# A change to a kernel

A Trainium2 kernel in Tile for eight cores. Each change is traced through the code before it is run; then its result is given, and at the end why.

## The inputs

From the reference program:

~~~python
kernel_name = 'mk_xattn_seq_d2_seqx_r2_ca45b9'
~~~

The reference program's inputs, by name, type and shape, before any split over the cores:

~~~text
x: bfloat16 [8, 512, 512]
ctx_1024: bfloat16 [8, 512, 512]
L0_xattn_Wq: bfloat16 [512, 512]
L0_xattn_Wk: bfloat16 [512, 512]
L0_xattn_Wv: bfloat16 [512, 512]
L1_xattn_gq: bfloat16 [512]
L1_xattn_bq: bfloat16 [512]
L1_xattn_gkv: bfloat16 [512]
L1_xattn_bkv: bfloat16 [512]
L1_xattn_Wq: bfloat16 [512, 512]
L1_xattn_Wkv: bfloat16 [512, 1024]
L1_xattn_Wproj: bfloat16 [512, 512]
L1_xattn_bproj: bfloat16 [512]
L1_xattn_gm: bfloat16 [512]
L1_xattn_bm: bfloat16 [512]
L1_xattn_W1: bfloat16 [512, 2048]
L1_xattn_b1: bfloat16 [2048]
L1_xattn_W2: bfloat16 [2048, 512]
L1_xattn_b2: bfloat16 [512]
~~~

## The kernel

This version passes the check below.

~~~python
import concourse.bass as bass
from concourse import mybir
from concourse.libnrt import (
    PhysicalAddress,
    get_dma_mask_from_physical,
    logical_to_physical_core_id,
)
from concourse.masks import make_identity
BF = mybir.dt.bfloat16
F32 = mybir.dt.float32
I32 = mybir.dt.int32
ACT = mybir.ActivationFunctionType
ALU = mybir.AluOpType
P = 128
D = 512
HID = 2048
SCALE = 32.0 ** -0.5
EPS = 1e-5
RS_MIN = 1e-30
RS_MAX = 1e30
GROUP = [list(range(8))]
def input_shard_spec():
    return {}
def kernel(tc, ins, outs):
    nc = tc.nc
    x, ctx = ins["x"], ins["ctx_1024"]
    w0 = [ins["L0_xattn_Wq"], ins["L0_xattn_Wk"], ins["L0_xattn_Wv"]]
    out = outs[0]
    V, S, T, G = nc.vector, nc.scalar, nc.tensor, nc.gpsimd
    with (
        tc.sbuf_pool(name="const", bufs=1) as cp,
        tc.sbuf_pool(name="work", bufs=1) as wp,
        tc.psum_pool(name="ps_s", bufs=2) as ps_s,
        tc.psum_pool(name="ps_a", bufs=2) as ps_a,
        tc.psum_pool(name="ps_g", bufs=2) as ps_g,
    ):
        ctx0 = cp.tile([P, 4, D], BF, tag="A", name="ctx0")
        c0v = ctx[0].rearrange("(t p) d -> p t d", p=P)
        for t in range(2):
            S.dma_start(ctx0[:, t], c0v[:, t])
        for t in range(2, 4):
            nc.sync.dma_start(ctx0[:, t], c0v[:, t])
        pid = nc.sync.partition_id()
        hf = pid % 2
        g0 = pid // 2
        S.preload_act_table_set("natural_log_exp_and_others")
        w0t = cp.tile([P, 3, D], BF, name="w0t")
        x0h = cp.tile([P, 2, D], BF, name="x0h")
        for i in (1, 0):
            nc.sync.dma_start(w0t[:, i, :], w0[i][bass.ds(g0 * P, P), :])
        nc.sync.dma_start(x0h[:], x[0, bass.ds(hf * 256, 256), :].rearrange("(t p) d -> p t d", p=P))
        nc.sync.dma_start(w0t[:, 2, :], w0[2][bass.ds(g0 * P, P), :])
        yc = cp.tile([P, 4, D], BF, tag="C", name="yc")
        nc.sync.dma_start(yc[:], ctx[bass.ds(pid, 1), :, :].rearrange("a (t p) d -> p (a t) d", p=P))
        wkv = cp.tile([P, 4, 2 * D], BF, name="wkv")
        nc.sync.dma_start(wkv[:], ins["L1_xattn_Wkv"].rearrange("(k p) c -> p k c", p=P))
        xo = cp.tile([P, 4, D], BF, name="xo")
        nc.sync.dma_start(xo[:], x[bass.ds(pid, 1), :, :].rearrange("a (t p) d -> p (a t) d", p=P))
        wq = cp.tile([P, 4, D], BF, name="wq")
        nc.sync.dma_start(wq[:], ins["L1_xattn_Wq"].rearrange("(k p) c -> p k c", p=P))
        wpr = cp.tile([P, 4, D], BF, name="wpr")
        w1 = cp.tile([P, 4, HID], BF, name="w1")
        w2 = cp.tile([P, 16, D], BF, name="w2")
        ident = cp.tile([P, P], BF, name="ident")
        make_identity(nc, ident[:])
        vecs_kv = cp.tile([8, P], BF, name="vecs_kv")
        vecs = cp.tile([32, P], BF, name="vecs")
        order = ["gkv", "bkv", "gq", "bq", "gm", "bm", "b1"]
        for i, n in enumerate(order):
            v = ins["L1_xattn_" + n]
            r = v.shape[0] // P
            dst = vecs_kv[4 * i:4 * i + r, :] if i < 2 else vecs[4 * i - 8:4 * i - 8 + r, :]
            G.dma_start(dst, v.rearrange("(r p) -> r p", p=P))
        bprb = cp.tile([P, D], BF, name="bprb")
        G.dma_start(bprb[:], ins["L1_xattn_bproj"][None, :].to_broadcast([P, D]))
        b2b = cp.tile([P, D], BF, name="b2b")
        G.dma_start(b2b[:], ins["L1_xattn_b2"][None, :].to_broadcast([P, D]))
        epsc = cp.tile([P, 1], F32, name="epsc")
        V.memset(epsc[:], EPS)
        warm = cp.tile([P, D], BF, name="warm")
        V.memset(warm[:], 0.0)
        pw = ps_g.tile([P, D], F32, tag="g", name="pw")
        for i in range(5):
            T.matmul(pw[:], warm[:, 0:P], warm[:], start=True, stop=True)
        v0 = cp.tile([P, 4, 4, 33], BF, name="v0")
        V.memset(v0[:, :, :, 32:33], 1.0)
        v1 = cp.tile([P, 4, 16, 33], BF, name="v1")
        V.memset(v1[:, :, :, 32:33], 1.0)
        cols = cp.tile([P, 40], F32, name="cols")
        ones = cp.tile([P, 1], BF, name="ones")
        V.memset(ones[:], 1.0)
        def col(n, k):
            i = order.index(n) * 4 + k
            return cols[:, i:i + 1]
        def transposes(pt, src, nt, k):
            for t in range(nt):
                T.transpose(pt[:, t, :], src[:, t, k * P:(k + 1) * P], ident[:])
        class Unit:
            def __init__(self, kT, qT, vaug, hbase, dst, oT, rs, nm):
                self.kT, self.qT, self.vaug, self.hbase, self.dst, self.oT, self.nm = kT, qT, vaug, hbase, dst, oT, nm
                self.rs = rs
                self.pbs = {}
                self.av = None
            def scores(self, hp, kp):
                s = ps_s.tile([P, 2, 2, 256], F32, tag="s", name="s" + self.nm)
                for k2 in range(2):
                    kc = kp * 2 + k2
                    for j in range(2):
                        r = 32 * (hp * 2 + j)
                        T.matmul(s[:, j, k2, :], self.kT[r:r + 32, kc * P:(kc + 1) * P], self.qT[r:r + 32, :],
                                 start=True, stop=True, tile_position=(r, 0))
                pb = wp.tile([P, 2, 2, 256], BF, tag="p", name="p" + self.nm, bufs=6)
                S.activation(pb[:], s[:], ACT.Exp, scale=SCALE)
                self.pbs[hp, kp] = pb
            def values(self, hp):
                if self.av is None:
                    self.av = ps_a.tile([P, 2, 4, 33], F32, tag="av", name="av" + self.nm)
                for j in range(2):
                    h = hp * 2 + j
                    for qc in range(2):
                        for kc in range(4):
                            T.matmul(self.av[:, qc, h, :], self.pbs[hp, kc // 2][:, j, kc % 2, qc * P:(qc + 1) * P],
                                     self.vaug[:, kc, self.hbase + h, :], start=kc == 0, stop=kc == 3)
            def normalize(self):
                av = self.av
                rs = self.rs.rearrange("p (q h o) -> p q h o", q=2, o=1)
                V.reciprocal(rs, av[:, :, :, 32:33])
                V.tensor_tensor(self.dst.rearrange("p q (h d) -> p q h d", d=32), av[:, :, :, 0:32],
                                rs.to_broadcast([P, 2, 4, 32]), ALU.mult)
            def to_oT(self):
                pt = ps_a.tile([P, 2, P], BF, tag="av", name="pto")
                transposes(pt, self.dst, 2, 0)
                V.tensor_copy(self.oT, pt[:].rearrange("p t q -> p (t q)"))
        class Norm:
            def __init__(self, n):
                self.n = n
                self.st = wp.tile([P, n, 6], F32, tag="lnst%d" % n, name="st", bufs=2)
                self.mv = wp.tile([P, n, 2], F32, tag="lnmv%d" % n, name="mv", bufs=2)
                self.rstd = wp.tile([P, n], F32, tag="lnrs%d" % n, name="rstd", bufs=2)
            def stats(self, i, src):
                V.bn_stats(self.st[:, i, :], src)
                V.bn_aggr(self.mv[:, i, :], self.st[:, i, :])
            def finish(self, act=False):
                n = self.n
                if act:
                    lv = wp.tile([P, n], F32, tag="lnlv", name="lv", bufs=2)
                    S.activation(lv[:], self.mv[:, :, 1], ACT.Ln, bias=epsc[:])
                    S.activation(self.rstd[:], lv[:], ACT.Exp, scale=-0.5)
                    return
                va = wp.tile([P, n], F32, tag="lnva", name="va")
                V.tensor_scalar(va[:], self.mv[:, :, 1], EPS, None, ALU.add)
                sh = wp.tile([P, n], I32, tag="lnsh", name="sh")
                V.tensor_scalar(sh[:], va[:].bitcast(I32), 1, None, ALU.logical_shift_right)
                yv = wp.tile([P, n], F32, tag="lny", name="yv")
                V.tensor_scalar(yv[:].bitcast(I32), sh[:], -1.0, float(0x5F3759DF), ALU.mult, ALU.add)
                for it in range(3):
                    t1 = wp.tile([P, n], F32, tag="lnt1", name="t1", bufs=2)
                    V.tensor_tensor(t1[:], yv[:], yv[:], ALU.mult)
                    t2 = wp.tile([P, n], F32, tag="lnt2", name="t2", bufs=2)
                    V.scalar_tensor_tensor(t2[:], t1[:], -0.5, va[:], ALU.mult, ALU.mult)
                    ynew = self.rstd if it == 2 else wp.tile([P, n], F32, tag="lnyn", name="ynew", bufs=2)
                    V.scalar_tensor_tensor(ynew[:], t2[:], 1.5, yv[:], ALU.add, ALU.mult)
                    yv = ynew
            def finish_tile(self, i):
                lv = wp.tile([P, 1], F32, tag="lnlv1", name="lv1", bufs=2)
                S.activation(lv[:], self.mv[:, i, 1:2], ACT.Ln, bias=epsc[:])
                S.activation(self.rstd[:, i:i + 1], lv[:], ACT.Exp, scale=-0.5)
            def apply(self, i, dst, src):
                V.tensor_scalar(dst, src, self.mv[:, i, 0:1], self.rstd[:, i:i + 1], ALU.subtract, ALU.mult)
        def scale_shift(eng, dst, src, gname, bname, k):
            if eng is V:
                V.tensor_scalar(dst, src, col(gname, k), col(bname, k), ALU.mult, ALU.add)
            else:
                S.activation(dst, src, ACT.Identity, scale=col(gname, k), bias=col(bname, k))
        def to_features(k2, dst, src, half, gname, bname, nm, engs, pool=ps_g, tag="g"):
            pt = pool.tile([P, 2, 2, P], BF, tag=tag, name="ptf" + nm)
            for kk in range(2):
                for t in range(2):
                    k = 2 * k2 + kk
                    T.transpose(pt[:, kk, t, :], src[:, 2 * half + t, k * P:(k + 1) * P], ident[:])
            for kk in range(2):
                k = 2 * k2 + kk
                scale_shift(engs[kk], dst[:, k, :], pt[:, kk].rearrange("p t q -> p (t q)"), gname, bname, k)
        ET = mybir.EngineType
        manual = tc.manual_schedule(engines={ET.PE, ET.DVE, ET.Activation})
        manual.__enter__()
        ctx0T = cp.tile([P, 4, D], BF, tag="B", name="ctx0T")
        for t in range(4):
            pool, tag = ((ps_g, "g"), (ps_s, "s"))[t % 2]
            pt = pool.tile([P, 4, P], BF, tag=tag, name="pt")
            for k in range(4):
                T.transpose(pt[:, k, :], ctx0[:, t, k * P:(k + 1) * P], ident[:])
            (V.tensor_copy if t % 2 == 0 else S.copy)(ctx0T[:, :, t * P:(t + 1) * P], pt[:])
        w0T = cp.tile([P, 3, 4, P], BF, name="w0T")
        def w0_transpose(i, eng):
            pt = ps_a.tile([P, 4, P], BF, tag="av", name="ptw")
            for k in range(4):
                T.transpose(pt[:, k, :], w0t[:, i, k * P:(k + 1) * P], ident[:])
            eng(w0T[:, i], pt[:])
        w0_transpose(1, V.tensor_copy)
        w0_transpose(0, S.copy)
        x0T = cp.tile([P, 4, 256], BF, name="x0T")
        for k2 in range(2):
            pool, tag = ((ps_g, "g"), (ps_s, "s"))[k2]
            pt = pool.tile([P, 2, 2, P], BF, tag=tag, name="ptx")
            for kk in range(2):
                for t in range(2):
                    T.transpose(pt[:, kk, t, :], x0h[:, t, (2 * k2 + kk) * P:(2 * k2 + kk + 1) * P], ident[:])
            (V.tensor_copy, S.copy)[k2](x0T[:, 2 * k2:2 * k2 + 2, :], pt[:].rearrange("p k t q -> p k (t q)"))
        nkv = Norm(4)
        kT0 = cp.tile([P, D], BF, name="kT0")
        pk = ps_g.tile([P, D], F32, tag="g", name="pk")
        for k in range(4):
            T.matmul(pk[:], w0T[:, 1, k, :], ctx0T[:, k, :], start=k == 0, stop=k == 3)
        V.tensor_copy(kT0[:], pk[:])
        qT0 = cp.tile([P, 256], BF, name="qT0")
        pq = ps_g.tile([P, 256], F32, tag="g", name="pq")
        for k in range(4):
            T.matmul(pq[:], w0T[:, 0, k, :], x0T[:, k, :], start=k == 0, stop=k == 3)
        S.copy(qT0[:], pq[:])
        att = cp.tile([P, 2, P], BF, name="att")
        rs_all = cp.tile([P, 9, 8], F32, name="rs_all")
        u0 = Unit(kT0, qT0, v0, 0, att[:], None, rs_all[:, 8, :], "0")
        w0_transpose(2, V.tensor_copy)
        u0.scores(0, 0)
        u0.scores(0, 1)
        pcol = ps_a.tile([P, 8], BF, tag="av", name="pcol")
        T.transpose(pcol[:], vecs_kv[:], ident[:8, :8])
        V.tensor_copy(cols[:, 0:8], pcol[:])
        nkv.stats(0, yc[:, 0, :])
        nkv.stats(1, yc[:, 1, :])
        nkv.stats(2, yc[:, 2, :])
        pv = ps_g.tile([P, 4, P], F32, tag="g", name="pv")
        def v0_proj(kc):
            for k in range(4):
                T.matmul(pv[:, kc, :], ctx0T[:, k, kc * P:(kc + 1) * P], w0T[:, 2, k, :], start=k == 0, stop=k == 3)
        yn = cp.tile([P, 4, D], BF, tag="Dd", name="yn")
        ynT = cp.tile([P, 4, D], BF, name="ynT")
        def y_features(k, eng):
            pt = ps_g.tile([P, 4, P], BF, tag="g", name="pty")
            transposes(pt, yn, 4, k)
            scale_shift(eng, ynT[:, k, :], pt[:].rearrange("p t q -> p (t q)"), "gkv", "bkv", k)
        v0_proj(0)
        v0_proj(1)
        u0.scores(1, 0)
        v0_proj(2)
        v0_proj(3)
        V.tensor_copy(v0[:, :, :, 0:32], pv[:].rearrange("p c (h d) -> p c h d", d=32))
        nkv.stats(3, yc[:, 3, :])
        u0.scores(1, 1)
        nkv.finish(act=True)
        u0.values(0)
        for t in range(2):
            nkv.apply(t, yn[:, t, :], yc[:, t, :])
        u0.values(1)
        u0.normalize()
        for t in range(2, 4):
            nkv.apply(t, yn[:, t, :], yc[:, t, :])
        for k in range(4):
            y_features(k, (S, V)[k % 2])
        attA = cp.tile([P, 8, 256], BF, name="attA")
        with tc.collective(replica_groups=GROUP, shared_outs=[attA[:]], sems=1) as cc:
            (recv,) = cc.sems
            inc = cc.remote_dma_broadcast_einops(attA[:], att[:].rearrange("p a b -> p (a b)"), remote_sem=recv,
                                                 repeat="R p f -> S p R f")
            cc.wait_inc(recv, inc, acquire=[attA[:]])
        kT = cp.tile([P, 4, D], BF, name="kT")
        def keys(g, eng):
            pk1 = ps_g.tile([P, D], F32, tag="g", name="pk1")
            for k in range(4):
                T.matmul(pk1[:], wkv[:, k, g * P:(g + 1) * P], ynT[:, k, :], start=k == 0, stop=k == 3)
            eng(kT[:, g, :], pk1[:])
        def vals(g, eng):
            pv1 = ps_g.tile([P, 4, P], F32, tag="g", name="pv1")
            for kc in range(4):
                for k in range(4):
                    T.matmul(pv1[:, kc, :], ynT[:, k, kc * P:(kc + 1) * P], wkv[:, k, D + g * P:D + (g + 1) * P],
                             start=k == 0, stop=k == 3)
            eng(v1[:, :, 4 * g:4 * g + 4, 0:32], pv1[:].rearrange("p c (h d) -> p c h d", d=32))
        x1 = cp.tile([P, 4, D], BF, name="x1")
        xn = cp.tile([P, 4, D], BF, name="xn")
        xqT = cp.tile([P, 2, 4, 256], BF, name="xqT")
        qT = cp.tile([P, 2, 4, 256], BF, name="qT")
        av5 = attA[:].rearrange("p (g h) (q d) -> p g h q d", h=2, q=2)
        def residual(half, layer0=None, hook=None):
            n = Norm(2)
            for q in range(2):
                t = 2 * half + q
                if layer0 is None:
                    V.tensor_tensor(x1[:, t, :].rearrange("p (g d) -> p g d", g=4),
                                    xo[:, t, :].rearrange("p (g d) -> p g d", g=4),
                                    av5[:, :, half, q, :], ALU.add)
                else:
                    V.tensor_tensor(x1[:, t, :], xo[:, t, :], layer0[:, t, :], ALU.add)
                n.stats(q, x1[:, t, :])
                if hook:
                    hook(n, q)
            return n
        def queries(half, g):
            pq1 = ps_g.tile([P, 256], F32, tag="g", name="pq1")
            for k in range(4):
                T.matmul(pq1[:], wq[:, k, g * P:(g + 1) * P], xqT[:, half, k, :], start=k == 0, stop=k == 3)
            V.tensor_copy(qT[:, half, g, :], pq1[:])
        def q_features(half, k2, engs):
            to_features(k2, xqT[:, half], xn, half, "gq", "bq", "q", engs)
        keys(0, S.copy)
        nq = residual(0, hook=lambda n, q: (n.finish_tile(q), q == 0 and vals(0, S.copy)))
        keys(1, S.copy)
        pcol2 = ps_g.tile([P, 32], BF, tag="g", name="pcol2")
        T.transpose(pcol2[:], vecs[:], ident[:32, :32])
        V.tensor_copy(cols[:, 8:40], pcol2[:])
        nq.apply(0, xn[:, 0, :], x1[:, 0, :])
        nq.apply(1, xn[:, 1, :], x1[:, 1, :])
        V.tensor_copy(w1[0:1, 0, 0:1], x1[0:1, 1, 0:1])
        V.tensor_copy(w2[0:1, 0, 0:1], x1[0:1, 1, 0:1])
        V.tensor_copy(wpr[0:1, 0, 0:1], x1[0:1, 1, 0:1])
        nc.sync.dma_start(w1[:], ins["L1_xattn_W1"].rearrange("(k p) c -> p k c", p=P))
        nc.sync.dma_start(w2[:], ins["L1_xattn_W2"].rearrange("(k p) c -> p k c", p=P))
        nc.sync.dma_start(wpr[:], ins["L1_xattn_Wproj"].rearrange("(k p) c -> p k c", p=P))
        o = cp.tile([P, 4, D], BF, tag="A", name="o")
        oT = cp.tile([P, 2, 4, 256], BF, name="oT")
        x1b = cp.tile([P, 4, D], BF, name="x1b")
        x2 = cp.tile([P, 4, D], BF, tag="Dd", name="x2")
        x2b = cp.tile([P, 4, D], BF, name="x2b")
        xm = cp.tile([P, 4, D], BF, tag="B", name="xm")
        xmT = cp.tile([P, 2, 4, 256], BF, name="xmT")
        h = cp.tile([P, 2, 16, 256], BF, name="h")
        y = cp.tile([P, 4, D], BF, tag="C", name="y")
        yA = [cp.tile([P, 7, D], BF, name="yA%d" % t) for t in range(4)]
        def proj(half, q):
            t = 2 * half + q
            pp = ps_g.tile([P, D], F32, tag="g", name="pp")
            for g in range(4):
                T.matmul(pp[:], oT[:, half, g, q * P:(q + 1) * P], wpr[:, g, :], start=g == 0, stop=g == 3)
            V.tensor_tensor(x2[:, t, :], pp[:], x1b[:, t, :], ALU.add)
        def add_b2(half, eng=G):
            for t in (2 * half, 2 * half + 1):
                eng.tensor_tensor(x2b[:, t, :], x2[:, t, :], b2b[:], ALU.add)
        def m_features(half, k2):
            pool, tag = (ps_a, "av") if half and k2 else (ps_g, "g")
            to_features(k2, xmT[:, half], xm, half, "gm", "bm", "m", (V, S if half else V), pool, tag)
        def mlp1(half, c):
            if half == 0 or c % 2:
                ph = ps_g.tile([P, 256], F32, tag="g", name="ph")
            else:
                ph = ps_s.tile([P, 256], F32, tag="s", name="phb")
            for k in range(4):
                T.matmul(ph[:], w1[:, k, c * P:(c + 1) * P], xmT[:, half, k, :], start=k == 0, stop=k == 3)
            if half == 0:
                V.tensor_scalar(h[:, 0, c, :], ph[:], col("b1", c), None, ALU.add)
            else:
                S.activation(h[:, 1, c, :], ph[:], ACT.Gelu, bias=col("b1", c))
        def mlp2(half, q, c0=0, c1=D, hook=None):
            t = 2 * half + q
            py = ps_g.tile([P, D], F32, tag="g", name="py")
            for c in range(16):
                T.matmul(py[:, c0:c1], h[:, half, c, q * P:(q + 1) * P], w2[:, c, c0:c1], start=c == 0, stop=c == 15)
                if c == 9 and hook:
                    hook()
            V.tensor_tensor(y[:, t, c0:c1], py[:, c0:c1], x2b[:, t, c0:c1], ALU.add)
        ptq = [ps_g.tile([P, 2, 2, P], BF, tag="g", name="ptq0"), ps_a.tile([P, 2, 2, P], BF, tag="av", name="ptq1")]
        for t in range(2):
            for k in range(4):
                T.transpose(ptq[k // 2][:, k % 2, t, :], xn[:, t, k * P:(k + 1) * P], ident[:])
        for k in range(4):
            scale_shift((V, S)[k % 2], xqT[:, 0, k, :], ptq[k // 2][:, k % 2].rearrange("p t q -> p (t q)"),
                        "gq", "bq", k)
        queries(0, 0)
        fill = {}
        norms = {}
        def at(step, f, *a):
            fill.setdefault(step, []).append((f, a))
        def residual_q1():
            norms["q"] = residual(1)
        def norm_q1():
            n = norms["q"]
            n.finish(act=True)
            n.apply(0, xn[:, 2, :], x1[:, 2, :])
            n.apply(1, xn[:, 3, :], x1[:, 3, :])
        def add_bproj():
            for t in range(4):
                G.tensor_tensor(x1b[:, t, :], x1[:, t, :], bprb[:], ALU.add)
        def norm2_stats(half):
            norms[half] = n = Norm(2)
            for q in range(2):
                n.stats(q, x2[:, 2 * half + q, :])
        def norm2_apply(half, act=False):
            n = norms[half]
            n.finish(act=act)
            for q in range(2):
                n.apply(q, xm[:, 2 * half + q, :], x2[:, 2 * half + q, :])
        at(0, vals, 1, V.tensor_copy)
        at(1, queries, 0, 1)
        at(1, residual_q1)
        at(2, keys, 2, V.tensor_copy)
        at(4, norm_q1)
        at(4, queries, 0, 2)
        at(5, add_bproj)
        at(6, vals, 2, V.tensor_copy)
        at(8, keys, 3, V.tensor_copy)
        at(9, q_features, 1, 0, (V, V))
        at(10, queries, 0, 3)
        at(11, q_features, 1, 1, (V, V))
        at(12, vals, 3, V.tensor_copy)
        at(14, queries, 1, 0)
        at(16, queries, 1, 1)
        at(18, queries, 1, 2)
        at(20, proj, 0, 0)
        at(21, proj, 0, 1)
        at(21, norm2_stats, 0)
        at(23, norm2_apply, 0, True)
        at(23, queries, 1, 3)
        at(25, add_b2, 0)
        at(25, m_features, 0, 0)
        at(25, m_features, 0, 1)
        for c in range(8):
            at(min(26 + c, 31), mlp1, 0, c)
        units = []
        for half in range(2):
            for g in range(4):
                units.append(Unit(kT[:, g, :], qT[:, half, g, :], v1, 4 * g,
                                  o[:, 2 * half:2 * half + 2, g * P:(g + 1) * P], oT[:, half, g, :],
                                  rs_all[:, 4 * half + g, :], "1"))
        for step in range(32):
            u, r = divmod(step, 4)
            units[u].scores(r // 2, r % 2)
            if r == 3:
                units[u].values(0)
            if r == 1 and u:
                units[u - 1].values(1)
                units[u - 1].normalize()
            if r == 3 and u:
                units[u - 1].to_oT()
            for f, a in fill.get(step, []):
                f(*a)
        u = units[7]
        u.values(1)
        u.normalize()
        clip = wp.tile([P, 9, 8], F32, name="clip")
        V.tensor_scalar(clip[:], rs_all[:], RS_MIN, RS_MAX, ALU.max, ALU.min)
        same = wp.tile([P, 9, 8], F32, name="same")
        V.tensor_tensor(same[:], clip[:], rs_all[:], ALU.is_equal)
        count = wp.tile([P, 1], F32, name="count")
        V.tensor_reduce(count[:], same[:].rearrange("p a b -> p (a b)"), mybir.AxisListType.X, ALU.add)
        counts = wp.tile([P, 16], BF, name="counts")
        V.tensor_copy(counts[:], count[:].to_broadcast([P, 16]))
        counts_all = wp.tile([P, 8, 16], BF, name="counts_all")
        with tc.collective(replica_groups=GROUP, shared_outs=[counts_all[:]], sems=1) as cc:
            (recv,) = cc.sems
            inc = cc.remote_dma_broadcast_einops(counts_all[:], counts[:], remote_sem=recv, repeat="R p f -> S p R f")
            cc.wait_inc(recv, inc, acquire=[counts_all[:]])
        for c4 in range(2):
            S.activation(h[:, 0, 4 * c4:4 * c4 + 4, :], h[:, 0, 4 * c4:4 * c4 + 4, :], ACT.Gelu)
        for c in range(8, 12):
            mlp1(0, c)
        u.to_oT()
        S.activation(h[:, 0, 8:12, :], h[:, 0, 8:12, :], ACT.Gelu)
        for c in range(12, 16):
            mlp1(0, c)
        S.activation(h[:, 0, 12:16, :], h[:, 0, 12:16, :], ACT.Gelu)
        proj(1, 0)
        proj(1, 1)
        norm2_stats(1)
        norm2_apply(1)
        add_b2(1)
        def half_features():
            m_features(1, 0)
            m_features(1, 1)
        mlp2(0, 0)
        mlp2(0, 1, hook=half_features)
        for c in range(16):
            mlp1(1, c)
        for q in range(2):
            for c0, c1 in ((0, 256), (256, 512)):
                mlp2(1, q, c0, c1)
        total = ps_a.tile([1, 8], F32, tag="av", name="total")
        T.matmul(total[:], ones[:], counts_all[:, :, 0], start=True, stop=True)
        total_sum = wp.tile([1, 1], F32, name="total_sum")
        V.tensor_reduce(total_sum[:], total[:], mybir.AxisListType.X, ALU.add)
        flag = wp.tile([1, 1], I32, name="flag")
        V.tensor_scalar(flag[:], total_sum[:], float(8 * P * 72), None, ALU.is_lt)
        manual.__exit__(None, None, None)
        pieces = [(0, 0, D), (1, 0, D), (2, 0, 256), (2, 256, D), (3, 0, 256), (3, 256, D)]
        for t, a, b in pieces:
            S.dma_start(out[0, t * P:(t + 1) * P, a:b], y[:, t, a:b])
        with tc.collective(replica_groups=GROUP, shared_outs=[t[:] for t in yA], sems=len(pieces),
                           alternate_barrier_sems=True) as cc:
            for arm in tc.SwitchCoreId([ET.Pool, ET.SP], n=128):
                lg = arm.logical
                rank = lg % 8
                if rank:
                    root = logical_to_physical_core_id(lg - rank, arm.node_id_4, trn_type="TRN2")
                    pa = PhysicalAddress.from_phys(root, node_id=arm.node_id_4)
                    mask = get_dma_mask_from_physical(arm.pa.phys, root)
                    for i, (t, a, b) in enumerate(pieces):
                        cc.remote_dma(yA[t][:, rank - 1, a:b], y[:, t, a:b], remote_sem=cc.sems[i], pid=pa.pnc,
                                      routing_id=pa.rid, dma_engine_mask=mask)
                else:
                    cc.wait_entry_barrier(synchronizes=[t[:] for t in yA])
                    inc = 0
                    for r in range(1, 8):
                        src = logical_to_physical_core_id(lg + r, arm.node_id_4, trn_type="TRN2")
                        inc += bin(get_dma_mask_from_physical(src, arm.pa.phys)).count("1")
                    for i, (t, a, b) in enumerate(pieces):
                        cc.wait_inc(cc.sems[i], inc, acquire=[yA[t][:, :, a:b]])
                        nc.sync.dma_start(out[1:8, t * P:(t + 1) * P, a:b].rearrange("r p d -> p r d"),
                                          yA[t][:, :, a:b])
        def exact_attention(kTg, qTg, vaug, hbase, dst):
            for qc in range(4):
                for hp in range(2):
                    s = ps_s.tile([P, 2, D], F32, tag="s", name="fs")
                    for j in range(2):
                        r = 32 * (2 * hp + j)
                        T.matmul(s[:, j, :], qTg(r, qc), kTg[r:r + 32, :], start=True, stop=True,
                                 tile_position=(r, 0))
                    mx = wp.tile([P, 2], F32, tag="fmx", name="fmx")
                    V.tensor_reduce(mx[:], s[:], mybir.AxisListType.X, ALU.max)
                    nm = wp.tile([P, 2], F32, tag="fnm", name="fnm")
                    V.tensor_scalar(nm[:], mx[:], -SCALE, None, ALU.mult)
                    pb = wp.tile([P, 2, D], BF, tag="p", name="fp", bufs=6)
                    for j in range(2):
                        S.activation(pb[:, j, :], s[:, j, :], ACT.Exp, scale=SCALE, bias=nm[:, j:j + 1])
                    pt = ps_g.tile([P, 2, 4, P], BF, tag="g", name="fpt")
                    for j in range(2):
                        for kc in range(4):
                            T.transpose(pt[:, j, kc, :], pb[:, j, kc * P:(kc + 1) * P], ident[:])
                    pT = wp.tile([P, 2, 4, P], BF, tag="p", name="fpT", bufs=6)
                    V.tensor_copy(pT[:], pt[:])
                    av = ps_a.tile([P, 2, 33], F32, tag="av", name="fav")
                    for j in range(2):
                        for kc in range(4):
                            T.matmul(av[:, j, :], pT[:, j, kc, :], vaug[:, kc, hbase + 2 * hp + j, :],
                                     start=kc == 0, stop=kc == 3)
                    rf = wp.tile([P, 2, 1], F32, tag="frf", name="frf")
                    V.reciprocal(rf[:], av[:, :, 32:33])
                    d0 = (hbase + 2 * hp) * 32
                    V.tensor_tensor(dst[:, qc, d0:d0 + 64].rearrange("p (h d) -> p h d", d=32), av[:, :, 0:32],
                                    rf[:].to_broadcast([P, 2, 32]), ALU.mult)
        unsafe = nc.values_load(flag[0:1, 0:1], engines=(ET.PE, ET.DVE, ET.Activation, ET.SP, ET.Pool), min_val=0,
                                max_val=1)
        with tc.If(unsafe > 0, preferred_fallthrough_block=False):
            hflat = h[:].rearrange("p a c q -> p (a c q)")
            fk = hflat[:, 0:2048].rearrange("p (g n) -> p g n", g=4)
            fq = hflat[:, 2048:4096].rearrange("p (g n) -> p g n", g=4)
            fv = hflat[:, 4096:4096 + 2112].rearrange("p (c h d) -> p c h d", c=4, d=33)
            V.memset(fv[:, :, :, 32:33], 1.0)
            mT = xqT[:].rearrange("p a k q -> p (a k q)").rearrange("p (k n) -> p k n", k=4)
            tT = qT[:].rearrange("p a k q -> p (a k q)").rearrange("p (k n) -> p k n", k=4)
            wT = xmT[:].rearrange("p a k q -> p (a k q)").rearrange("p (k n) -> p k n", k=4)
            def load_transposed(dst, raw, src):
                nc.sync.dma_start(raw[:], src.rearrange("(t p) d -> p t d", p=P))
                for k in range(4):
                    pt = ps_g.tile([P, 4, P], BF, tag="g", name="flt")
                    transposes(pt, raw, 4, k)
                    V.tensor_copy(dst[:, k, :], pt[:].rearrange("p t q -> p (t q)"))
            load_transposed(mT, xn, ctx[0])
            load_transposed(tT, xm, x[0])
            for i, (src, dst) in enumerate(((tT, fq), (mT, fk), (mT, None))):
                load_transposed(wT, xn if i % 2 else xm, w0[i])
                for g in range(4):
                    pp = ps_g.tile([P, D], F32, tag="g", name="fpp")
                    for k in range(4):
                        if dst is None:
                            T.matmul(pp[:], src[:, k, g * P:(g + 1) * P], wT[:, k, :], start=k == 0, stop=k == 3)
                        else:
                            T.matmul(pp[:], wT[:, k, g * P:(g + 1) * P], src[:, k, :], start=k == 0, stop=k == 3)
                    if dst is None:
                        V.tensor_copy(fv[:, g, :, 0:32], pp[:].rearrange("p (h d) -> p h d", d=32))
                    else:
                        V.tensor_copy(dst[:, g, :], pp[:])
            for g in range(4):
                exact_attention(fk[:, g, :], lambda r, qc, g=g: fq[r:r + 32, g, qc * P:(qc + 1) * P], fv, 4 * g, o)
            for half in range(2):
                n = residual(half, o)
                n.finish()
                for q in range(2):
                    t = 2 * half + q
                    n.apply(q, xn[:, t, :], x1[:, t, :])
                    V.tensor_tensor(x1b[:, t, :], x1[:, t, :], bprb[:], ALU.add)
                for k2 in range(2):
                    q_features(half, k2, (V, V))
                for g in range(4):
                    queries(half, g)
            for g in range(4):
                exact_attention(kT[:, g, :],
                                lambda r, qc, g=g: qT[r:r + 32, qc // 2, g, (qc % 2) * P:(qc % 2 + 1) * P], v1, 4 * g, o)
            for half in range(2):
                for g in range(4):
                    pt = ps_a.tile([P, 2, P], BF, tag="av", name="fpo")
                    transposes(pt, o[:, 2 * half:2 * half + 2, :], 2, g)
                    V.tensor_copy(oT[:, half, g, :], pt[:].rearrange("p t q -> p (t q)"))
                for q in range(2):
                    proj(half, q)
                add_b2(half, V)
            for half in range(2):
                norm2_stats(half)
                norm2_apply(half)
                m_features(half, 0)
                m_features(half, 1)
                for c in range(16):
                    mlp1(half, c)
                if half == 0:
                    for c4 in range(4):
                        S.activation(h[:, 0, 4 * c4:4 * c4 + 4, :], h[:, 0, 4 * c4:4 * c4 + 4, :], ACT.Gelu)
                for q in range(2):
                    mlp2(half, q)
            for t in range(4):
                yb = hflat[:, (t % 2) * 4096:(t % 2 + 1) * 4096].rearrange("p (r d) -> p r d", r=8)
                with tc.collective(replica_groups=GROUP, shared_outs=[yb], sems=1) as cc:
                    (recv,) = cc.sems
                    inc = cc.remote_dma_broadcast_einops(yb, y[:, t, :], remote_sem=recv, repeat="R p f -> S p R f")
                    cc.wait_inc(recv, inc, acquire=[yb])
                nc.sync.dma_start(out[:, t * P:(t + 1) * P, :].rearrange("r p d -> p r d"), yb)
~~~

## The check

Each version is built for the chip and then run in the instruction-level simulator with its race detector on. The run must end, and the outputs must be finite and agree with the reference within bounds. A version can fail by a data race, a semaphore race, a deadlock, NaN or inf, wrong values, a read of memory that it has not written, or a refusal by the build. The simulator fills memory that was never written with NaN and refuses most reads of bytes that still belong to an earlier tile. Tile gives a tile its slot at its first write; tiles of one tag take their slots in the order in which the code first writes them, while other ready work may be reordered; a deadlock over slots is found when the kernel is built. The race detector takes semaphore waits and drains, with what follows from them, as order. Queue order serves between TensorE's matmuls and transposes, except in the row-tile case below; on another engine it does not order a compute instruction's write after an earlier compute instruction's read, whatever the distance. It also counts as data races, when nothing orders them, two engines on one PSUM bank and 32-partition quadrant, reads included; two matmuls from different row tiles of one tiling mode into one bank and quadrant; and two Pool instructions in which different Q7 cores both read or both write the same 16 partitions, the cores being counted from each operand's start partition. A wait on an engine's compute instruction covers its earlier compute instructions. Most reads of SBUF or PSUM bytes last written under another tensor's name are refused, padding included.

## Change 1, to the kernel above

~~~diff
--- before.py
+++ after.py
@@ -79,9 +79,11 @@
         V.memset(epsc[:], EPS)
         warm = cp.tile([P, D], BF, name="warm")
         V.memset(warm[:], 0.0)
-        pw = ps_g.tile([P, D], F32, tag="g", name="pw")
-        for i in range(5):
-            T.matmul(pw[:], warm[:, 0:P], warm[:], start=True, stop=True)
+        def keep_warm(n):
+            pw = ps_a.tile([P, D], F32, tag="av", name="pw")
+            for i in range(n):
+                T.matmul(pw[:], warm[:, 0:P], warm[:], start=True, stop=True)
+        keep_warm(5)
         v0 = cp.tile([P, 4, 4, 33], BF, name="v0")
         V.memset(v0[:, :, :, 32:33], 1.0)
         v1 = cp.tile([P, 4, 16, 33], BF, name="v1")
@@ -249,15 +251,16 @@
         nkv.stats(3, yc[:, 3, :])
         u0.scores(1, 1)
         nkv.finish(act=True)
+        keep_warm(3)
         u0.values(0)
-        for t in range(2):
-            nkv.apply(t, yn[:, t, :], yc[:, t, :])
         u0.values(1)
+        keep_warm(4)
         u0.normalize()
-        for t in range(2, 4):
+        for t in range(4):
             nkv.apply(t, yn[:, t, :], yc[:, t, :])
         for k in range(4):
-            y_features(k, (S, V)[k % 2])
+            y_features(k, S)
+            keep_warm(1)
         attA = cp.tile([P, 8, 256], BF, name="attA")
         with tc.collective(replica_groups=GROUP, shared_outs=[attA[:]], sems=1) as cc:
             (recv,) = cc.sems
@@ -265,47 +268,63 @@
                                                  repeat="R p f -> S p R f")
             cc.wait_inc(recv, inc, acquire=[attA[:]])
         kT = cp.tile([P, 4, D], BF, name="kT")
-        def keys(g, eng):
+        def run(steps):
+            for _ in steps:
+                pass
+        def keys_steps(g, eng):
             pk1 = ps_g.tile([P, D], F32, tag="g", name="pk1")
             for k in range(4):
                 T.matmul(pk1[:], wkv[:, k, g * P:(g + 1) * P], ynT[:, k, :], start=k == 0, stop=k == 3)
+                if k < 3:
+                    yield
             eng(kT[:, g, :], pk1[:])
-        def vals(g, eng):
+        def vals_steps(g, eng):
             pv1 = ps_g.tile([P, 4, P], F32, tag="g", name="pv1")
             for kc in range(4):
                 for k in range(4):
                     T.matmul(pv1[:, kc, :], ynT[:, k, kc * P:(kc + 1) * P], wkv[:, k, D + g * P:D + (g + 1) * P],
                              start=k == 0, stop=k == 3)
+                if kc < 3:
+                    yield
             eng(v1[:, :, 4 * g:4 * g + 4, 0:32], pv1[:].rearrange("p c (h d) -> p c h d", d=32))
+        def keys(g, eng):
+            run(keys_steps(g, eng))
+        def vals(g, eng):
+            run(vals_steps(g, eng))
         x1 = cp.tile([P, 4, D], BF, name="x1")
         xn = cp.tile([P, 4, D], BF, name="xn")
         xqT = cp.tile([P, 2, 4, 256], BF, name="xqT")
         qT = cp.tile([P, 2, 4, 256], BF, name="qT")
         av5 = attA[:].rearrange("p (g h) (q d) -> p g h q d", h=2, q=2)
+        def add_layer0(half, q):
+            t = 2 * half + q
+            V.tensor_tensor(x1[:, t, :].rearrange("p (g d) -> p g d", g=4),
+                            xo[:, t, :].rearrange("p (g d) -> p g d", g=4), av5[:, :, half, q, :], ALU.add)
         def residual(half, layer0=None, hook=None):
             n = Norm(2)
             for q in range(2):
                 t = 2 * half + q
                 if layer0 is None:
-                    V.tensor_tensor(x1[:, t, :].rearrange("p (g d) -> p g d", g=4),
-                                    xo[:, t, :].rearrange("p (g d) -> p g d", g=4),
-                                    av5[:, :, half, q, :], ALU.add)
+                    add_layer0(half, q)
                 else:
                     V.tensor_tensor(x1[:, t, :], xo[:, t, :], layer0[:, t, :], ALU.add)
                 n.stats(q, x1[:, t, :])
                 if hook:
                     hook(n, q)
             return n
-        def queries(half, g):
+        def queries_steps(half, g):
             pq1 = ps_g.tile([P, 256], F32, tag="g", name="pq1")
             for k in range(4):
                 T.matmul(pq1[:], wq[:, k, g * P:(g + 1) * P], xqT[:, half, k, :], start=k == 0, stop=k == 3)
+                if k == 1:
+                    yield
             V.tensor_copy(qT[:, half, g, :], pq1[:])
+        def queries(half, g):
+            run(queries_steps(half, g))
         def q_features(half, k2, engs):
             to_features(k2, xqT[:, half], xn, half, "gq", "bq", "q", engs)
         keys(0, S.copy)
         nq = residual(0, hook=lambda n, q: (n.finish_tile(q), q == 0 and vals(0, S.copy)))
-        keys(1, S.copy)
         pcol2 = ps_g.tile([P, 32], BF, tag="g", name="pcol2")
         T.transpose(pcol2[:], vecs[:], ident[:32, :32])
         V.tensor_copy(cols[:, 8:40], pcol2[:])
@@ -327,29 +346,37 @@
         h = cp.tile([P, 2, 16, 256], BF, name="h")
         y = cp.tile([P, 4, D], BF, tag="C", name="y")
         yA = [cp.tile([P, 7, D], BF, name="yA%d" % t) for t in range(4)]
-        def proj(half, q):
+        def proj_steps(half, q):
             t = 2 * half + q
             pp = ps_g.tile([P, D], F32, tag="g", name="pp")
             for g in range(4):
                 T.matmul(pp[:], oT[:, half, g, q * P:(q + 1) * P], wpr[:, g, :], start=g == 0, stop=g == 3)
+                if g < 3:
+                    yield
             V.tensor_tensor(x2[:, t, :], pp[:], x1b[:, t, :], ALU.add)
+        def proj(half, q):
+            run(proj_steps(half, q))
         def add_b2(half, eng=G):
             for t in (2 * half, 2 * half + 1):
                 eng.tensor_tensor(x2b[:, t, :], x2[:, t, :], b2b[:], ALU.add)
         def m_features(half, k2):
             pool, tag = (ps_a, "av") if half and k2 else (ps_g, "g")
             to_features(k2, xmT[:, half], xm, half, "gm", "bm", "m", (V, S if half else V), pool, tag)
-        def mlp1(half, c):
-            if half == 0 or c % 2:
+        def mlp1_steps(half, c, split=False):
+            if split or c % 2:
                 ph = ps_g.tile([P, 256], F32, tag="g", name="ph")
             else:
                 ph = ps_s.tile([P, 256], F32, tag="s", name="phb")
             for k in range(4):
                 T.matmul(ph[:], w1[:, k, c * P:(c + 1) * P], xmT[:, half, k, :], start=k == 0, stop=k == 3)
-            if half == 0:
-                V.tensor_scalar(h[:, 0, c, :], ph[:], col("b1", c), None, ALU.add)
+                if k == 1:
+                    yield
+            if split:
+                V.tensor_scalar(h[:, half, c, :], ph[:], col("b1", c), None, ALU.add)
             else:
-                S.activation(h[:, 1, c, :], ph[:], ACT.Gelu, bias=col("b1", c))
+                S.activation(h[:, half, c, :], ph[:], ACT.Gelu, bias=col("b1", c))
+        def mlp1(half, c):
+            run(mlp1_steps(half, c))
         def mlp2(half, q, c0=0, c1=D, hook=None):
             t = 2 * half + q
             py = ps_g.tile([P, D], F32, tag="g", name="py")
@@ -362,6 +389,7 @@
         for t in range(2):
             for k in range(4):
                 T.transpose(ptq[k // 2][:, k % 2, t, :], xn[:, t, k * P:(k + 1) * P], ident[:])
+        keys(1, S.copy)
         for k in range(4):
             scale_shift((V, S)[k % 2], xqT[:, 0, k, :], ptq[k // 2][:, k % 2].rearrange("p t q -> p (t q)"),
                         "gq", "bq", k)
@@ -370,13 +398,16 @@
         norms = {}
         def at(step, f, *a):
             fill.setdefault(step, []).append((f, a))
-        def residual_q1():
-            norms["q"] = residual(1)
-        def norm_q1():
+        def residual_q1(q):
+            if q == 0:
+                norms["q"] = Norm(2)
             n = norms["q"]
-            n.finish(act=True)
-            n.apply(0, xn[:, 2, :], x1[:, 2, :])
-            n.apply(1, xn[:, 3, :], x1[:, 3, :])
+            add_layer0(1, q)
+            n.stats(q, x1[:, 2 + q, :])
+            n.finish_tile(q)
+        def apply_q1():
+            for q in range(2):
+                norms["q"].apply(q, xn[:, 2 + q, :], x1[:, 2 + q, :])
         def add_bproj():
             for t in range(4):
                 G.tensor_tensor(x1b[:, t, :], x1[:, t, :], bprb[:], ALU.add)
@@ -389,32 +420,43 @@
             n.finish(act=act)
             for q in range(2):
                 n.apply(q, xm[:, 2 * half + q, :], x2[:, 2 * half + q, :])
-        at(0, vals, 1, V.tensor_copy)
-        at(1, queries, 0, 1)
-        at(1, residual_q1)
-        at(2, keys, 2, V.tensor_copy)
-        at(4, norm_q1)
-        at(4, queries, 0, 2)
-        at(5, add_bproj)
-        at(6, vals, 2, V.tensor_copy)
-        at(8, keys, 3, V.tensor_copy)
-        at(9, q_features, 1, 0, (V, V))
-        at(10, queries, 0, 3)
-        at(11, q_features, 1, 1, (V, V))
-        at(12, vals, 3, V.tensor_copy)
-        at(14, queries, 1, 0)
-        at(16, queries, 1, 1)
-        at(18, queries, 1, 2)
-        at(20, proj, 0, 0)
-        at(21, proj, 0, 1)
-        at(21, norm2_stats, 0)
-        at(23, norm2_apply, 0, True)
-        at(23, queries, 1, 3)
-        at(25, add_b2, 0)
-        at(25, m_features, 0, 0)
-        at(25, m_features, 0, 1)
-        for c in range(8):
-            at(min(26 + c, 31), mlp1, 0, c)
+        def features_steps(f, *a):
+            f(*a)
+            return
+            yield
+        at(1, residual_q1, 0)
+        at(3, residual_q1, 1)
+        at(5, apply_q1)
+        at(6, add_bproj)
+        def norm2_half0():
+            norm2_stats(0)
+            norm2_apply(0, True)
+            add_b2(0)
+            budget[0] += 512
+        split = 4
+        cp_ = V.tensor_copy
+        jobs = [(0, 4, queries_steps, 0, 1), (0, 7, vals_steps, 1, cp_), (0, 8, keys_steps, 2, cp_),
+                (0, 8, queries_steps, 0, 2), (0, 11, vals_steps, 2, cp_), (0, 12, keys_steps, 3, cp_),
+                (0, 12, queries_steps, 0, 3), (7, 15, features_steps, q_features, 1, 0, (V, V)),
+                (7, 15, features_steps, q_features, 1, 1, (V, V)), (0, 15, vals_steps, 3, cp_),
+                (0, 16, queries_steps, 1, 0), (0, 20, queries_steps, 1, 1), (0, 24, queries_steps, 1, 2),
+                (20, 32, proj_steps, 0, 0), (20, 32, proj_steps, 0, 1),
+                (20, 32, features_steps, norm2_half0), (0, 28, queries_steps, 1, 3),
+                (26, 32, features_steps, m_features, 0, 0), (26, 32, features_steps, m_features, 0, 1)]
+        jobs += [(27, 32, mlp1_steps, 0, c, True) for c in range(split)]
+        budget = [0]
+        active = []
+        def filler(step, cols):
+            budget[0] = min(budget[0] + cols, 2048)
+            while jobs and (jobs[0][1] <= step + 1 or (jobs[0][0] <= step and budget[0] >= 512)):
+                if not active:
+                    active.append(jobs[0][2](*jobs[0][3:]))
+                budget[0] -= 512
+                try:
+                    next(active[0])
+                except StopIteration:
+                    active.clear()
+                    jobs.pop(0)
         units = []
         for half in range(2):
             for g in range(4):
@@ -433,6 +475,7 @@
                 units[u - 1].to_oT()
             for f, a in fill.get(step, []):
                 f(*a)
+            filler(step, (1024, 640, 1024, 640)[r])
         u = units[7]
         u.values(1)
         u.normalize()
@@ -449,15 +492,12 @@
             (recv,) = cc.sems
             inc = cc.remote_dma_broadcast_einops(counts_all[:], counts[:], remote_sem=recv, repeat="R p f -> S p R f")
             cc.wait_inc(recv, inc, acquire=[counts_all[:]])
-        for c4 in range(2):
-            S.activation(h[:, 0, 4 * c4:4 * c4 + 4, :], h[:, 0, 4 * c4:4 * c4 + 4, :], ACT.Gelu)
-        for c in range(8, 12):
+        S.activation(h[:, 0, 0:split, :], h[:, 0, 0:split, :], ACT.Gelu)
+        for c in range(split, 10):
             mlp1(0, c)
         u.to_oT()
-        S.activation(h[:, 0, 8:12, :], h[:, 0, 8:12, :], ACT.Gelu)
-        for c in range(12, 16):
+        for c in range(10, 16):
             mlp1(0, c)
-        S.activation(h[:, 0, 12:16, :], h[:, 0, 12:16, :], ACT.Gelu)
         proj(1, 0)
         proj(1, 1)
         norm2_stats(1)
@@ -599,9 +639,6 @@
                 m_features(half, 1)
                 for c in range(16):
                     mlp1(half, c)
-                if half == 0:
-                    for c4 in range(4):
-                        S.activation(h[:, 0, 4 * c4:4 * c4 + 4, :], h[:, 0, 4 * c4:4 * c4 + 4, :], ACT.Gelu)
                 for q in range(2):
                     mlp2(half, q)
             for t in range(4):
~~~

### Trace

1. The diff, in order.
   - The warm-up becomes `keep_warm(n)`, and its tile `pw` [128,512] F32 (one bank) moves from `ps_g` to `ps_a` tag "av". It is called with 5, then with 3 and 4 around `u0.values`, then with 1 after each `y_features`.
   - The four `nkv.apply` calls follow `normalize`, and `y_features` always uses ACT.
   - `keys`, `vals`, `queries`, `proj` and `mlp1` become generators with `run` wrappers.
   - `add_layer0` is factored out.
   - `keys(1)` moves behind the `ptq` transposes.
   - `residual_q1` is split by q and uses `finish_tile`.
   - The step table becomes `jobs` plus `filler` with a column budget.
   - `mlp1(0,c)` uses the split add only for c 0..3, and otherwise Gelu directly from PSUM.
   - Tail Gelu calls and the fallback's half-0 Gelu go.

2. `keep_warm`. Could a `pw` tile, which nothing reads, block "av"? The order of "av" first writes here is pw(5), ptw 1, ptw 0, ptw 2, pcol, pw(3), av of u0, pw(4), then four pw(1). With two slots, pcol and av share one and pw(3) and pw(4) the other. pw(4) waits only for pw(3), which is earlier PE work. The first pw(1) may need av's slot, freed by `u0.normalize()`, which the DVE issues before any `nkv.apply`. `normalize` needs only `values`, which PE has behind it. No cycle forms.

3. Row tiles in those banks. Does a warm matmul meet a matmul of another row tile with nothing between? `pw` contracts `warm[:, 0:P]` over 128 partitions, as do av, ptw and ptq1. pcol contracts 8 partitions, but `V.tensor_copy(cols[:, 0:8], pcol[:])` reads it before its slot is freed, so a wait separates them. `warm` is memset in full. Within PE, MATMULs complete in program order, as the Trainium skill's page on TensorE states.

4. `y_features(k, S)`: `scale_shift` takes the `S.activation(... ACT.Identity, scale=col, bias=col)` branch. The operands are [P,1] columns of `cols[:, 0:8]`, written by the pcol copy earlier. An ACT read of bf16 PSUM and write to SBUF is legal. All four `yn` rows are written before `transposes(pt, yn, 4, k)`.

5. `keys(1)`. ptq0 holds one `ps_g` slot until `scale_shift`, which now comes after `keys(1)`. Does pk1 find a slot? The other slot's last tile is pcol2, freed by its DVE copy, issued earlier. pk1's evacuation is `S.copy`, ahead of the ACT `scale_shift` calls and dependent only on PE. It closes. `kT[:,1]` is first read at step 4.

6. Filler budget. Costs: 512 per `next`; keys, vals and proj take 4, queries and mlp1 2, features 1. Budgets by hand:
   - Step 0: 1024, queries(0,1) done, 0 left.
   - Steps 1 to 3: vals 1 done, 256 left.
   - Steps 4 to 6: keys 2 done; queries(0,2) half done, 384 left.
   - Step 7: queries(0,2) done, vals 2 begun, 0.
   - Steps 8 and 9: vals 2 done, 128.
   - Steps 10 and 11: keys 3 finishes, forced by `12 <= step + 1`; queries(0,3) forced; -1280.
   - Step 14: 1408; both q_features and vals 3 forced, -1664.
   - Step 15: queries(1,0) forced, -2048.

   Needs: unit 1 scores at step 4, unit 2 at 8, unit 3 at 12, unit 4 at 16; values of units 1, 2, 3 at steps 7, 11, 15. Every producer is issued a step or more earlier.

7. queries(1,3) has deadline 28 but sits behind proj and `norm2_half0` with deadline 32, and the loop tests only `jobs[0]`. Could unit 7 read `qT[:,1,3]` unwritten at step 28? Continuing: step 18 has 640, queries(1,1) half; step 19 forced to finish, 256. Step 20: 1280, queries(1,2) done, 256. Step 21: one proj(0,0) part, 384. Step 22: two, 384. Step 23: proj(0,0) done and one part of proj(0,1), 0. Step 24: two, 0. Step 25: done, 128. Step 26: 1152; `norm2_half0` refunds its 512, then queries(1,3) takes both parts, 128. It is written two steps before its reader.

8. The rest of the queue: step 27 m_features 0 (256 left); step 28 m_features 1 and half of c=0; step 29 c=0 done; step 30 c=1; step 31 forces c=2 and 3, since 32 <= 32. Nothing remains. proj starts at step 21, after unit 3's `to_oT` at step 19, so `oT[:,0,0:4]` is complete.

9. A suspended generator keeps an open accumulation in a `ps_g` bank across steps. Does something else start a group there? In the loop, scores use `ps_s`, and values and `to_oT` use `ps_a`; only filler jobs use `ps_g`, one active at a time. `start=k == 0` therefore clears bits only in the job's own bank. The PSUM page's warning about a second open group in one bank is not met: vals' four groups share a bank but each ends before the next begins.

10. `residual_q1(0)` at step 1, (1) at step 3, `apply_q1` at 5, `add_bproj` at 6. `norms["q"]` is the second `Norm(2)` and takes the second slot of bufs=2; the third, at step 26, reuses `nq`'s, whose applies are long issued. `lv1` has two slots, each read by the next ACT instruction. `rstd` is written per column before `apply`. `xn` rows 2, 3 precede q_features at 14, and `x1b` precedes proj's evacuation.

11. Python details: `budget` is a closure bound before the call; `features_steps` is a generator despite its early return; `cols` in `filler` is a local parameter. `jobs[0][3:]` for mlp1 gives (0, c, True), so `split` selects `ps_g` and the DVE add.

12. Gelu coverage. c 0..3 are pre-activations, then one in-place Gelu over `h[:, 0, 0:split, :]`; c 4..9 and 10..15 apply Gelu with the b1 bias directly. Every c gets it exactly once. In the fallback `mlp1(half, c)` has split False, so the removed Gelu would have been a second one. The even-c [P,256] F32 tile goes to `ps_s` after the last exp of scores frees it. `fq`, `fk` and `fv` alias `h` but are consumed before the fallback's mlp1.

13. `u.to_oT()` for unit 7 follows c=9 and precedes proj(1,0), which reads `oT[:,1,3]`. The c 4..9 Gelus need ACT only, so PE and ACT advance in the same order.

14. Weighing. The riskiest new access is unit 7's read of `qT[:,1,3]`, closed by the budget reaching 1152 at step 26, before scores at step 28. No slot cycle, unwritten read or doubled activation was found. The forecast is a pass.

Verdict before the run: it passes the check (chance of passing: 89 in 100).

### Result

The version passed the check.

## Why change 1 passed

A near version read memory that it had not written, or went out of bounds:

~~~text
concourse.bass_interp.WorkerFailure: Worker process crashed during simulation: 1 (exit code 1), 2 (exit code 1), 3 (exit code 1), 4 (exit code 1), 5 (exit code 1), 6 (exit code 1), 7 (exit code 1), 8 (exit code 1)
Worker 1 raised RuntimeError: Attempt to read data for sbuf tensor x2_453 (id: 58) accessed memory that's uninitialized
(The other workers' errors are in this exception's `raised`, and on stderr.)
~~~

From that version to this one:

~~~diff
--- before.py
+++ after.py
@@ -429,7 +429,9 @@
         at(5, apply_q1)
         at(6, add_bproj)
-        at(23, norm2_stats, 0)
-        at(24, norm2_apply, 0, True)
-        at(25, add_b2, 0)
+        def norm2_half0():
+            norm2_stats(0)
+            norm2_apply(0, True)
+            add_b2(0)
+            budget[0] += 512
         split = 4
         cp_ = V.tensor_copy
@@ -439,5 +441,6 @@
                 (7, 15, features_steps, q_features, 1, 1, (V, V)), (0, 15, vals_steps, 3, cp_),
                 (0, 16, queries_steps, 1, 0), (0, 20, queries_steps, 1, 1), (0, 24, queries_steps, 1, 2),
-                (20, 32, proj_steps, 0, 0), (20, 32, proj_steps, 0, 1), (0, 28, queries_steps, 1, 3),
+                (20, 32, proj_steps, 0, 0), (20, 32, proj_steps, 0, 1),
+                (20, 32, features_steps, norm2_half0), (0, 28, queries_steps, 1, 3),
                 (26, 32, features_steps, m_features, 0, 0), (26, 32, features_steps, m_features, 0, 1)]
         jobs += [(27, 32, mlp1_steps, 0, c, True) for c in range(split)]
~~~

The place that could most easily have broken is the read of `x2` by `norm2_stats(0)`. `proj_steps` writes `x2` only in its fourth part, and the filler decides when that part is issued. By the printed budget, proj(0,0) ends in step 23's `filler` call and proj(0,1) in step 25's.

Now `norm2_half0` is queued directly after both. `filler` starts only `jobs[0]` and reaches the next job through `jobs.pop(0)`, so the stats come after both projections whatever the budget is. Here that is step 26.

The near version had `at(23, norm2_stats, 0)` beside the same proj jobs. The loop runs `fill.get(step, [])` before `filler(...)`, so at step 23 proj(0,0) lacked its last part and proj(0,1) had not begun. `n.stats` read an `x2` that no traced instruction had written, and the message names `x2_453` as "uninitialized". The reading instruction is not named.

The rule comes from the code and the message: by itself, Tile orders a read only after a write already traced.

On a chip. No chip run of this version is shown, and a pass in the simulator leaves that open.

The trace in hindsight. The forecast was right. Step 7 decides it: proj(0,1) is done at step 25 and `norm2_half0` runs at step 26. The recounted budgets of steps 6 to 8 agree. The trace set these facts down without asking about the `x2` read that the near version failed on; step 14 ranked unit 7's `qT[:,1,3]` as riskiest instead.

Step 13 is false in "The c 4..9 Gelus need ACT only": each reads `ph`, which `T.matmul` fills on PE first. Its order still holds, since those matmuls are issued before `u.to_oT()`.

The pass settles the doubts over the "av" slots when the kernel is built, and over the open groups in `ps_g` in the simulator.

To carry over. When fixed-step work becomes a budgeted queue, compute the step at which each producer's last part is issued, and check that every consumer still pinned to a fixed step comes later or sits behind it in the queue.
